# A change to a kernel

A Trainium2 kernel in raw Bass. Each change is traced through the code before it is run; then its result is given, and at the end why.

## The inputs

The reference program's inputs, by name, type and shape:

~~~text
x: float32 [256, 1024]
src: int32 [8192]
dst: int32 [8192]
L0_gnn_W_hh: float32 [2048, 1024]
L0_gnn_b_hh: float32 [1024]
L0_gnn_W_oo: float32 [2048, 1024]
L0_gnn_b_oo: float32 [1024]
L0_gnn_W_ho: float32 [2048, 1024]
L0_gnn_b_ho: float32 [1024]
L0_gnn_W_a: float32 [1024, 1]
L0_gnn_b_a: float32 [1]
L0_gnn_W_hn: float32 [2048, 1024]
L0_gnn_b_hn: float32 [1024]
L0_gnn_W_on: float32 [2048, 1024]
L0_gnn_b_on: float32 [1024]
L1_gnn_W: float32 [1024, 1024]
L1_gnn_a: float32 [1, 2048]
~~~

## The kernel

This version passes the check below. Parts that the changes do not touch are left out, as marked.

~~~python
from contextlib import ExitStack
import concourse.bass as bass
from concourse import mybir
P = 128
N = 256
D = 1024
E = 8192
NH = 64
E_HH, E_OO = 128, 640
E_ST = E_HH + E_OO
E_HO = E - E_ST
JH = E_HO // P
JS = JH // 2
JO = E_OO // P
Q = 64
NC = (N // Q) ** 2
# ... lines 17 to 20 left out
NG = 3
# ... lines 22 to 24 left out
NB = 4
# ... lines 26 to 35 left out
def gnn_two_layers(nc, x, src, dst, W_hh, b_hh, W_oo, b_oo, W_ho, b_ho, W_a, b_a, W_hn, b_hn, W_on, b_on,
                   L1_W, L1_a, out):
    ctx = ExitStack()
    with ctx:
        def sb(name, shape, dt=F32, stack=ctx):
            return stack.enter_context(nc.sbuf_tensor(name, shape, dt))
        def sem(name):
            return ctx.enter_context(nc.semaphore(name))
        x_nat = sb("x_nat", [P, 2, D])
        xT_hi = sb("xT_hi", [P, KC, N], F32R)
        xT_lo = sb("xT_lo", [P, KC, N], F32R)
        before_lows = ExitStack()
        W_raw = sb("W_raw", [P, NS, 2, D], F32, before_lows)
        before_lows.close()
        lo_in_raw = sb("lo_in_raw", [P, NS, 2, D], F32R)
        W_hi = sb("W_hi", [P, NB, D], F32R)
        W_lo = sb("W_lo", [P, NB, D], F32R)
        before_hi_w = ExitStack()
        wa_bc = sb("wa_bc", [P, D], F32, before_hi_w)
        before_hi_w.close()
        hi_w = sb("hi_w", [P, D], F32R)
        before_hi_45 = ExitStack()
        bias_bc = sb("bias_bc", [P, 2, D], F32, before_hi_45)
        before_hi_45.close()
        hi_45 = sb("hi_45", [P, 2, D], F32R)
        before_hi = ExitStack()
        b_ho_bc = sb("b_ho_bc", [P, D], F32, before_hi)
        before_hi.close()
        hi_3 = sb("hi_3", [P, D], F32R)
        ident = sb("ident", [P, P])
# ... lines 66 to 70 left out
        zero_b = sb("zero_b", [1, 512], BF16)
        st_col = sb("st_col", [P, 2, 1 + JO], I32)
        st_colf = sb("st_colf", [P, 2, 1 + JO])
        keys = sb("keys", [P, NT, 3])
        steer = sb("steer", [1, NT + LAG, 4], I32)
        st_logit = sb("st_logit", [P, 1 + JO])
        part_f = sb("part_f", [P, 3, 1 + JO])
        part_b = sb("part_b", [P, 2, 1 + JO], BF16)
        rest = sb("rest", [P, 1 + JO])
# ... lines 80 to 86 stand in the diff
        before_ends.close()
        sc = sb("sc", [P, U, 3, Q])
        junk = sb("junk", [P, D], BF16)
        small = sb("small", [P, 64])
        dots, dot_parts = (small[:, k:k + 4].rearrange("p (h k) -> p h k", h=2) for k in (34, 38))
        y_sums, less_mean, squares, rstd = (small[:, k:k + 4] for k in (46, 50, 54, 58))
        slopes = small[:, 14:16]
        eps_ln = sb("eps_ln", [P, 1])
        warm = sb("warm", [P, 2])
        deviations = sb("deviations", [P, 2])
        ba_bc = sb("ba_bc", [P, 1])
        before_sums = ExitStack()
        place_no = sb("place_no", [P, P, JS], BF16, before_sums)
        cle = sb("cle", [P, NT, NC], BF16, before_sums)
        before_sums.close()
        S_log = sb("S_log", [P, 3, 2, N])
        S_cnt = sb("S_cnt", [P, 3, 2, N])
        regions = ExitStack()
        before_A = ExitStack()
        tabs = sb("tabs", [P, 2, 2, D], F32, before_A)
        before_A.close()
        before_A2 = ExitStack()
        last_rows = sb("last_rows", [P, D], F32, before_A2)
        before_A2.close()
        A_tab = sb("A_tab", [P, 4, D], F32R, regions)
        before_rows = ExitStack()
        x_rows = sb("x_rows", [P, 2, D], F32, before_rows)
        before_rows.close()
        before_B = ExitStack()
        rows = sb("rows", [P, NR, D], F32, before_B)
        before_B.close()
        B_tab = sb("B_tab", [P, 4, D], F32R, regions)
        before_halves = ExitStack()
        hh_x = sb("hh_x", [P, 2, KC, P], F32, before_halves)
        before_halves.close()
        x_both = sb("x_both", [P, KC, 2, 2, Q], F32R, regions)
        before_hi_01 = ExitStack()
        st_oh = sb("st_oh", [P, 2, 1 + JO, N], BF16, before_hi_01)
        st_scr = sb("st_scr", [P, 2, 3, N], BF16, before_hi_01)
        sort = ExitStack()
# ... lines 127 to 131 left out
        totals = sb("totals", [P, 2, NC], F32, sort)
# ... lines 133 to 141 left out
        ranks = ExitStack()
        cls_oh = sb("cls_oh", [P, NC, JH], BF16, ranks)
        gate = sb("gate", [P, NC, JH], BF16, ranks)
        ranks.close()
        tile_val = sb("tile_val", [P, JS, 2, NT], BF16, sort)
        sort.close()
        before_hi_01.close()
# ... lines 149 to 151 left out
        hi_2 = sb("hi_2", [P, D], F32R, regions)
        regions.close()
        last = ExitStack()
        PT = sb("PT", [P, 2, N], F32, last)
        zT_hi = sb("zT_hi", [P, KC, N], F32R, last)
        zT_lo = sb("zT_lo", [P, KC, N], F32R, last)
        z_both = sb("z_both", [P, KC, 2, 2, Q], F32R, last)
        x1 = sb("x1", [P, 2, D], F32, last)
        h1 = sb("h1", [P, 2, D], F32, last)
        y1 = sb("y1", [P, 2, D], F32, last)
        y2 = sb("y2", [P, 2, D], F32, last)
        bn_parts = sb("bn_parts", [Q, 2, D], F32R, last)
        pick_f = sb("pick_f", [Q, P + Q], F32, last)
        pick = sb("pick", [Q, P + Q], F32R, last)
        last.close()
        bn_rows = y2[0:Q]
        hi_apart = [hi_01[:, 0, :], hi_01[:, 1, :], hi_2[:], hi_3[:], hi_45[:, 0, :], hi_45[:, 1, :]]
        hi_early = [hi_2[:], hi_3[:], hi_w[:], oh[:].rearrange("p a b c -> p (a b c)")]
        soft = junk[:].bitcast(F32)
        tab_dram = [nc.dram_tensor(f"table{k}_scratch", [N, D], F32, kind="Internal").ap() for k in range(2)]
        key_dram = nc.dram_tensor("key_rows_scratch", [2, NT, P], U8, kind="Internal").ap()
        ps = ctx.enter_context(nc.psum_tensor("ps", [P, 4096], F32))
        G0, G1 = ps[:, 0:2048], ps[:, 2048:4096]
        def flat(T, a=0, b=KC):
            return T[:, a:b, :].rearrange("p c n -> p (c n)")
        def row_of(t):
            return rows[:, t - 1, :] if t <= NR else last_rows[:]
        def bank(b):
            return ps[:, b * 512:(b + 1) * 512]
# ... lines 181 to 196 left out
        lo_pool = sem("lo_pool")
        chunk_used = sem("chunk_used")
        pool_done = sem("pool_done")
        dve_done = sem("dve_done")
        setup_done = sem("setup_done")
        pe_step = sem("pe_step")
        act_step = sem("act_step")
# ... lines 204 to 229 left out
        update_order = [("hn", 0), ("on", 0), ("hn", 2), ("on", 2), ("on", 4), ("hn", 4), ("on", 6), ("hn", 6), ("hn", 8),
                        ("hn", 10), ("on", 8), ("hn", 12), ("on", 10), ("hn", 14), ("on", 12), ("on", 14)]
        stream += [(name, W_hn if name == "hn" else W_on, k) for name, k in update_order]
        stream += [("l1", L1_W, k) for k in range(0, KC, 2)]
        chunks = [(name, k + i) for name, _, k in stream for i in range(2)]
        END = {"ooA": 8, "ooB": 16, "hoA": 30, "hh": 40, "hoB": 48, "hn": 76, "upd": 80, "h1": 88}
        UX = END["hoB"] + 2 * NB + 2
        def by_pool(n):
            return END["hoB"] <= n < UX
        def split(n):
            return chunks[n][0] != "hh"
        def late(n):
# ... lines 242 to 250 stand in the diff
            return (len(in_ring(n)) - 1) % NB
        def halves(n):
            in_place = lo_in_raw[:, n // 2 % NS, n % 2, :]
            if late(n):
                return (hi_early[n - END["upd"]] if apart(n) else W_hi[:, ring(n), :]), in_place
            if apart(n):
# ... lines 257 to 271 stand in the diff
        def act_at(s):
            return ACT_STAGES.index(s) + 1
        def dve_at(s):
            return DVE_STAGES.index(s) + 1
        block = ctx.enter_context(nc.Block())
        @block.sync
        def _(sp):
            def x_half(k):
                own = slice(k * D // 2, (k + 1) * D // 2)
                sp.dma_start(x_nat[:, :, own], x[:, own].rearrange("(h p) d -> p h d", p=P)).then_inc(x_in[k], 16)
            x_half(0)
            for n, (name, W, k) in enumerate(stream):
                if n >= NS:
                    last_of = 2 * (n - NS) + 1
                    if not split(last_of) or apart(last_of):
                        sp.wait_ge(chunk_used, last_of + 1)
# ... lines 288 to 302 left out
            sp.dma_start(out[0:P, :], y2[:, 0, :]).then_inc(out_in, 16)
            sp.wait_ge(dve_step, dve_at("out1"))
            sp.dma_start(out[P:N, 0:512], y2[:, 1, 0:512]).then_inc(out_in, 16)
            sp.wait_ge(out_in, 48)
        @block.gpsimd
        def _(pool):
            mine = [0]
            def link(ins):
                mine[0] += 1
                ins.then_inc(pool_done, 1)
                pool.wait_ge(pool_done, mine[0])
            ga = nc.gpsimd
            exact = dict(allow_small_or_imprecise_dtypes=True)
            ga.memset(eps_ln[:], EPS_LN).then_inc(eps_made, 1)
            link(ga.memset(ident[:], 0.0))
            ga.affine_select(out=ident[:], in_=ident[:], compare_op=ALU.not_equal, fill=1.0, base=0, pattern=[[-1, P]],
                             channel_multiplier=1).then_inc(ident_made, 1)
            ga.iota(irow[:], pattern=[[1, N + 1]], base=0, channel_multiplier=0, **exact).then_inc(pool_done, 1)
            ga.memset(gate[:], 1.0).then_inc(pool_done, 1)
            ga.memset(tri[:], 1.0).then_inc(pool_done, 1)
            ga.memset(ones_b[:], 1.0).then_inc(pool_done, 1)
            ga.memset(ones_f[:], 1.0).then_inc(pool_done, 1)
            ga.memset(zero_b[:], 0.0).then_inc(pool_done, 1)
            pool.wait_ge(pool_done, 7)
            mine[0] = 7
            link(ga.affine_select(out=tri[:], in_=tri[:], compare_op=ALU.is_gt, fill=0.0, base=0,
                                  pattern=[[1, P]], channel_multiplier=-1))
            link(ga.memset(gate[:, :, 0:1], 0.0))
            for q in range(2):
                link(ga.iota(pcol[q * Q:(q + 1) * Q, 0:1], pattern=[[0, 1]], base=1, channel_multiplier=1, **exact))
            link(ga.tensor_scalar(pcol[:, 1:2], pcol[:, 0:1], -1.0, None, ALU.mult))
            ga.nop().then_inc(setup_done, 1)
# ... lines 335 to 338 left out
            def lows(a, b):
                for n in range(a, b):
                    if by_pool(n):
                        pool.wait_ge(hi_made, hi_count(n))
                        hi, lo = halves(n)
                        ga.tensor_tensor(lo, W_raw[:, n // 2 % NS, n % 2, :], hi.bitcast(F32), ALU.subtract) \
                          .then_inc(lo_pool, 1)
# ... lines 346 to 348 left out
            def add_targets(t):
                pool.wait_ge(sources_in[t - 1], 16)
                pool.indirect_dma_start(row_of(t), None, tab_dram[1], bass.IndirectOffsetOnAxis(st_col[:, 1, t:t + 1], 0),
                                        compute_op=ALU.add).then_inc(rows_in[t - 1], 16)
# ... lines 353 to 358 left out
            def ends(t):
# ... lines 360 to 362 left out
                link(ga.tensor_tensor(pair, irow[:, 1:Q + 1].unsqueeze(1).unsqueeze(1).broadcast_to([P, 2, 2, Q]),
                                      keys[:, t:t + 2, 0:2].unsqueeze(3).broadcast_to([P, 2, 2, Q]), ALU.subtract))
                ga.tensor_scalar(pair, pair, 0.0, None, ALU.is_equal).then_inc(ends_made, 1)
# ... lines 366 to 368 left out
            for a, b in ((0, 2), (2, NT)):
                if a:
                    pool.wait_ge(chunk_used, END["hh"])
# ... lines 372 to 374 left out
            for q in range(2):
                for i, part in enumerate((xT_hi, xT_lo) if q == 0 else (xT_lo, xT_hi)):
                    ga.tensor_copy(x_both[:, :, q, i, :], part[:, :, q * Q:(q + 1) * Q]).then_inc(both_made, 1)
            for t in range(0, NT, 2):
                ends(t)
                if t % 6 == 2 and 8 <= t <= 62:
                    lows(END["hoB"] + t // 6 - 1, END["hoB"] + t // 6)
            pool.wait_ge(gathered, NL)
# ... lines 383 to 388 stand in the diff
            pool.wait_ge(pe_step, pe_at("x1T1"))
            ga.tensor_scalar(x1[:], x1[:], -1.0, None, ALU.add).then_inc(x1_less_one, 1)
        @block.scalar
        def _(act):
            sa = nc.scalar
            for k, v in enumerate((src, dst)):
                act.dma_start(edges[:, k, :], v[E_ST:E].rearrange("(p j) -> p j", p=P)).then_inc(edges_in, 16)
            for k, v in enumerate((src, dst)):
# ... lines 397 to 399 left out
            sa.copy(warm[:, 0:1], eps_ln[:])
            def high(n):
                act.wait_ge(w_in[n // 2 % NS], 16 * (n // 2 // NS + 1))
                if len(in_ring(n)) > NB and not apart(n):
                    act.wait_ge(chunk_used, in_ring(n)[-1 - NB] + 1)
                sa.copy(halves(n)[0], W_raw[:, n // 2 % NS, n % 2, :]).then_inc(hi_made, 1)
            def highs(a, b):
                for n in range(a + NB, min(b + NB, len(chunks))):
                    high(n)
            def x_high(k):
                act.wait_ge(pe_step, pe_at(f"xT{k}"))
                sa.copy(flat(xT_hi, 4 * k, 4 * k + 4), G0[:, k * D:(k + 1) * D]).then_inc(act_step, 1)
            def places(k):
                own = slice(k * Q, (k + 1) * Q)
                sa.copy(place_no[:, own, :], irow[:, own].unsqueeze(2).broadcast_to([P, Q, JS])).then_inc(places_made, 1)
            def static_distances(a, b):
                for t in range(a, b):
                    for k in range(2):
                        sa.activation(st_oh[:, k, t, :], irow[:, 0:N], ACT.Abs, bias=st_colf[:, k, t:t + 1], scale=-1.0) \
                          .then_inc(st_dist_made, 1)
            def static_onehots(k):
                act.wait_ge(st_dist_made, 2 * (1 + JO))
                sa.activation(st_oh[:, k, :, :], st_oh[:, k, :, :], ACT.Relu, bias=1.0, scale=-1.0).then_inc(st_oh_made, 1)
            x_high(0)
            high(0)
            x_high(1)
            high(1)
            high(2)
            high(3)
            act.wait_ge(setup_done, 1)
            places(0)
            high(4)
            places(1)
            for n in range(5, 10):
                high(n)
            act.wait_ge(pe_step, pe_at("x_rowsT"))
            sa.copy(hh_x[:].rearrange("p k c n -> p (k c n)"), G0).then_inc(act_step, 1)
            high(10)
            high(11)
            act.wait_ge(dve_step, dve_at("ooA_out"))
            act.dma_start(tab_dram[0].rearrange("(h p) d -> p h d", p=P), tabs[:, 0, :, :]).then_inc(tabs_out[0], 16)
            high(12)
            static_distances(0, 2)
            high(13)
            static_distances(2, 4)
            high(14)
            static_distances(4, 6)
            high(15)
            static_onehots(0)
            high(16)
            static_onehots(1)
            for n in (17, 20, 21):
                high(n)
            act.wait_ge(chunk_used, END["ooB"])
            sa.copy(tabs[:, 1, :, :].rearrange("p h d -> p (h d)"), G0).then_inc(act_step, 1)
            act.wait_ge(act_step, act_at("ooB_out"))
# ... lines 456 to 458 left out
            def take(T, kind, b):
                sa.copy(T[:, kind, :, :].rearrange("p h n -> p (h n)"), bank(b)).then_inc(act_step, 1)
# ... lines 461 to 464 left out
            def table_high(tab, acc, a, b, f=0, width=D):
                for q in range(a, b):
                    r = (q % 2) * Q
                    sa.copy(tab[0:Q, q, f:f + width], acc[r:r + Q, (q // 2) * D + f:(q // 2) * D + f + width]) \
# ... lines 469 to 472 left out
            table_high(A_tab, G1, 0, 4)
            for n in range(END["hh"], END["hh"] + NB + 2):
                high(n)
# ... lines 476 to 479 left out
            for n in range(END["hh"] + NB + 2, END["hoB"]):
                high(n)
            act.wait_ge(pe_step, pe_at("hoB_0"))
            table_high(B_tab, G1, 0, 2)
            act.wait_ge(pe_step, pe_at("hoB_1"))
            table_high(B_tab, G1, 2, 4, 0, D // 2)
            act.wait_ge(chunk_used, END["hoB"])
            table_high(B_tab, G1, 2, 4, D // 2, D // 2)
            def distance(j):
                sa.activation(oh_dist[:, j % 2, :, :], key_rows[:, :, 2 * j * P:2 * (j + 1) * P], ACT.Abs,
                              bias=pcol[:, 1:2]).then_inc(dist_made, 1)
            def onehot(j):
# ... lines 492 to 494 left out
                sa.activation(oh[:, j % 2, :, :], oh_dist[:, j % 2, :, :], ACT.Relu, bias=1.0, scale=-1.0) \
                  .then_inc(oh_made, 1)
            def scale_ends(t):
                act.wait_ge(ends_made, t // 2 + 1)
                act.wait_ge(reduced, t + 1)
                sa.activation(sc[:, t % U, 2, :], sc[:, t % U, 1, :], ACT.Copy, scale=keys[:, t, 2:3]) \
# ... lines 501 to 506 left out
            for j in range(1, NT // 2):
# ... lines 508 to 510 left out
                if j % 3 == 2 and END["hoB"] + j // 3 < UX:
                    high(END["hoB"] + j // 3)
# ... lines 513 to 515 left out
            for t in range(NT - 4, NL):
                scale_ends(t)
            act.wait_ge(gathered, NL)
            for k, b in enumerate((b_hn, b_on)):
                act.dma_start(bn_rows[:, k, :], b.partition_broadcast(Q)).then_inc(biases_in, 16)
            act.wait_ge(scattered, 1 + JO + NL)
            for q in range(2):
                ins = sa.copy(S_cnt[q * Q:(q + 1) * Q, 2, :, :],
                              G0[0:Q, 0:D].rearrange("p (h q n) -> p q h n", h=2, n=N)[:, q, :, :])
# ... lines 525 to 530 stand in the diff
            high(UX + 1)
            act.wait_ge(dve_step, dve_at("maxima"))
            for h in range(2):
                sa.activation(S_log[:, :, h, :], S_log[:, :, h, :], ACT.Exp, bias=small[:, h:h + 1]) \
                    .then_inc(act_step, 1)
            high(UX + 2)
            high(UX + 3)
            for s in range(2):
                act.wait_ge(pe_step, pe_at(f"zT{s}"))
                sa.copy(flat(zT_hi, 4 * s, 4 * s + 4), G0[:, 0:D]).then_inc(act_step, 1)
                act.wait_ge(act_step, act_at(f"zT{s}"))
                for q in range(2):
                    ins = sa.copy(z_both[:, 4 * s:4 * s + 4, q, q, :],
                                  zT_hi[:, 4 * s:4 * s + 4, q * Q:(q + 1) * Q])
                ins.then_inc(act_step, 1)
                highs(UX + 2 * s, UX + 2 * s + 2)
            act.wait_ge(chunk_used, UX)
            for k in range(2):
                act.dma_start(bias_bc[:, k, :], L1_a[0, k * D:(k + 1) * D].partition_broadcast(P)) \
                   .then_inc(biases_in, 16)
# ... lines 551 to 561 stand in the diff
            def root(a, b, nth):
                act.wait_ge(squared, nth)
                sa.activation(deviations[:, a:b], squares[:, a:b], ACT.Sqrt, bias=eps_ln[:, 0:1], scale=1.0 / D) \
                    .then_inc(act_step, 1)
            def x1_high(h, a, b, stage_of):
                act.wait_ge(pe_step, pe_at(stage_of))
# ... lines 568 to 591 stand in the diff
            def powers(h):
                sa.activation(PT[:, h, :], G0[:, 0:N], ACT.Exp, bias=dots[:, h, 1:2], scale=-1.0)
                sa.activation(y2[:, 1, h * N:(h + 1) * N], G0[:, 0:N], ACT.Exp, bias=slopes[:, h:h + 1], scale=-SLOPE) \
                    .then_inc(act_step, 1)
            act.wait_ge(dve_step, dve_at("dots0"))
            h_copy(0, 0, D)
            act.wait_ge(dve_step, dve_at("dots1a"))
            h_copy(1, 0, 512)
            act.wait_ge(pe_step, pe_at("albc"))
            powers(0)
            act.wait_ge(dve_step, dve_at("dots1"))
            powers(1)
            h_copy(1, 512, D)
            def positive(h, a, b):
                sa.activation(y1[:, h, a:b], G1[:, h * D + a:h * D + b], ACT.Relu).then_inc(act_step, 1)
            def exponential(h, a, b):
                sa.activation(y2[:, h, a:b], G1[:, h * D + a:h * D + b], ACT.Exp, scale=small[:, 6 + h:7 + h]) \
                    .then_inc(act_step, 1)
            act.wait_ge(pe_step, pe_at("hp0"))
# ... lines 611 to 613 left out
            for part, (a, b) in ((1, (0, 512)), (2, (512, D))):
                act.wait_ge(pe_step, pe_at(f"hp{part}"))
# ... lines 616 to 619 left out
            deviation(0, h1[:, 0, :])
            root(0, 1, 3)
            act.wait_ge(dve_step, dve_at("mean3"))
            deviation(1, h1[:, 1, :])
            root(1, 2, 4)
            act.wait_ge(dve_step, dve_at("scale3"))
            sa.activation(y2[:, 1, 512:D], y1[:, 1, 512:D], ACT.Identity, bias=small[:, 10:11], scale=rstd[:, 1:2]) \
                .then_inc(act_step, 1)
            act.wait_ge(act_step, act_at("out3"))
            act.dma_start(out[P:N, 512:D], y2[:, 1, 512:D]).then_inc(out_in, 16)
        @block.vector
        def _(dve):
            v = nc.vector
            mine = [0]
            def link(ins):
                mine[0] += 1
                ins.then_inc(dve_done, 1)
                dve.wait_ge(dve_done, mine[0])
            said = [0]
            def stage(name):
                assert DVE_STAGES[said[0]] == name, name
                said[0] += 1
                v.nop().then_inc(dve_step, 1)
            def low(n):
                if not by_pool(n):
                    dve.wait_ge(hi_made, hi_count(n))
                    hi, lo = halves(n)
                    v.tensor_tensor(lo, W_raw[:, n // 2 % NS, n % 2, :], hi.bitcast(F32), ALU.subtract).then_inc(lo_made, 1)
            def lows(a, b):
                for n in range(a, b):
                    low(n)
            def x_low(k):
                own = (4 * k, 4 * k + 4)
                dve.wait_ge(act_step, act_at(f"xT{k}"))
                link(v.tensor_tensor(flat(xT_lo, *own), G0[:, k * D:(k + 1) * D], flat(xT_hi, *own).bitcast(F32),
# ... lines 655 to 690 left out
            dve.wait_ge(pe_step, pe_at("totals"))
# ... lines 692 to 717 left out
            dve.wait_ge(chunk_used, END["ooA"])
# ... lines 719 to 747 left out
            dve.wait_ge(pe_step, pe_at("perm0"))
# ... lines 749 to 753 left out
            def oo_logit(t):
                dve.wait_ge(rows_in[t - 1], 16)
                link(v.scalar_tensor_tensor(junk[:], row_of(t), 0.0, wa_bc[:], ALU.max, ALU.mult,
                                            accum_out=st_logit[:, t:t + 1]))
            def hh_logit():
                acc = G0[:, 0:D]
                dve.wait_ge(chunk_used, END["hh"])
                link(v.tensor_tensor(acc, acc, bias_bc[:, 0, :], ALU.add))
                link(v.scalar_tensor_tensor(junk[:], acc, 0.0, wa_bc[:], ALU.max, ALU.mult,
                                            accum_out=st_logit[:, 0:1]))
# ... lines 764 to 804 left out
            dve.wait_ge(pe_step, pe_at("perm1"))
# ... lines 806 to 808 left out
            dve.wait_ge(pe_step, pe_at("keysT"))
# ... lines 810 to 813 left out
            dve.wait_ge(act_step, act_at("C_hh"))
# ... lines 815 to 818 left out
            dve.wait_ge(chunk_used, END["hoA"])
# ... lines 820 to 827 left out
            dve.wait_ge(act_step, act_at("C_oo"))
# ... lines 829 to 832 left out
            low(END["hh"] + 2)
            static_operands(3, 2)
            static_operands(4, 3)
            low(END["hh"] + 3)
            static_operands(5, 4)
            static_operands(0, JO)
            lows(END["hh"] + NB, END["hoB"])
            for kind, sums in ((1, "L_oo"), (0, "L_hh")):
                dve.wait_ge(act_step, act_at(sums))
# ... lines 842 to 845 left out
            low_quarter(B_tab, G1, 4, 0, 2)
            low_quarter(B_tab, G1, 6, 2, 4, 0, D // 2)
            low_quarter(B_tab, G1, 8, 2, 4, D // 2, D // 2)
            stage("hoB_lo")
            def reduce_tile(t):
                acc = ps[:, (1 + (t + 2) % NG) * D:(2 + (t + 2) % NG) * D]
                dve.wait_ge(gathered, t + 1)
                v.scalar_tensor_tensor(acc, acc, 0.0, wa_bc[:], ALU.max, ALU.mult,
                                       accum_out=keys[:, t, 2:3]).then_inc(reduced, 1)
# ... lines 855 to 857 left out
            for q in range(2):
                link(v.tensor_copy(S_log[q * Q:(q + 1) * Q, 2, :, :],
                                   G0[Q:P, 0:D].rearrange("p (h q n) -> p q h n", h=2, n=N)[:, q, :, :]))
            dve.wait_ge(act_step, act_at("counts"))
# ... lines 862 to 866 left out
            for h in range(2):
                dve.wait_ge(act_step, act_at(f"soft{h}"))
                link(v.tensor_tensor(S_log[:, :, h, :], S_log[:, :, h, :], S_cnt[:, :, h, :], ALU.mult))
                link(v.tensor_tensor(S_log[:, 0, h, :], S_log[:, 0, h, :], S_log[:, 1, h, :], ALU.add))
                link(v.scalar_tensor_tensor(S_log[:, 0, h, :], S_log[:, 0, h, :], 1.0, S_log[:, 2, h, :],
                                            ALU.mult, ALU.add, accum_out=small[:, 4 + h:5 + h]))
            link(v.tensor_scalar(small[:, 6:8], small[:, 4:6], 0.0, None, ALU.is_equal))
            link(v.tensor_tensor(small[:, 4:6], small[:, 4:6], small[:, 6:8], ALU.add))
# ... lines 875 to 878 left out
            dve.wait_ge(pe_step, pe_at("PT"))
            link(v.tensor_copy(PT[:].rearrange("p h n -> p (h n)"), bank(0)))
            stage("PT")
            lows(UX, UX + NB)
            for s in range(2):
                dve.wait_ge(act_step, act_at(f"zT{s}"))
                own = (4 * s, 4 * s + 4)
                link(v.tensor_tensor(flat(zT_lo, *own), G0[:, 0:D], flat(zT_hi, *own).bitcast(F32), ALU.subtract))
                for q in range(2):
                    of = (slice(None), slice(*own), slice(q * Q, (q + 1) * Q))
                    link(v.tensor_copy(z_both[:, slice(*own), q, 1 - q, :], zT_lo[of]))
                dve.wait_ge(act_step, act_at(f"both{s}"))
                stage(f"zT{s}")
                lows(UX + NB + 2 * s, UX + NB + 2 * s + 2)
                if s == 0:
                    link(v.tensor_tensor(bn_parts[Q // 2:Q], bn_rows[Q // 2:Q], bn_parts[Q // 2:Q].bitcast(F32),
                                         ALU.subtract))
# ... lines 896 to 908 stand in the diff
            def inverse(a, b, name):
                dve.wait_ge(act_step, act_at(name))
                link(v.reciprocal(rstd[:, a:b], deviations[:, a:b]))
            def normalise(dest, part, h):
                link(v.tensor_scalar(dest, part, less_mean[:, h:h + 1], rstd[:, h:h + 1], ALU.add, ALU.mult))
            def x1_low(h, a, b, name):
                dve.wait_ge(act_step, act_at(name))
                own = slice(h * P, (h + 1) * P)
                link(v.tensor_tensor(xT_lo[:, a:b, own],
# ... lines 918 to 948 stand in the diff
            def source_dots(h):
                link(v.tensor_scalar(y2[:, 0, h * P:(h + 1) * P], ident[:], dots[:, h, 0:1], None, ALU.mult))
            dve.wait_ge(less_target, 1)
            dve.wait_ge(pe_step, pe_at("h_0"))
            for k in range(2):
                dot(0, k, 0, D, dots[:, 0, k:k + 1])
            link(v.tensor_scalar(slopes[:, 0:1], dots[:, 0, 1:2], SLOPE, None, ALU.mult))
            stage("dots0")
            source_dots(0)
            dve.wait_ge(pe_step, pe_at("h_1"))
            for k in range(2):
                dot(1, k, 0, 512, dot_parts[:, 0, k:k + 1])
            stage("dots1a")
            dve.wait_ge(chunk_used, END["h1"])
            for k in range(2):
                dot(1, k, 512, D, dot_parts[:, 1, k:k + 1])
                link(v.tensor_tensor(dots[:, 1, k:k + 1], dot_parts[:, 0, k:k + 1], dot_parts[:, 1, k:k + 1], ALU.add))
                if k == 0:
                    source_dots(1)
                    stage("al")
            link(v.tensor_scalar(slopes[:, 1:2], dots[:, 1, 1:2], SLOPE, None, ALU.mult))
            stage("dots1")
            for h in range(2):
                dve.wait_ge(act_step, act_at(f"exp{h}"))
                link(v.tensor_tensor(PT[:, h, :], PT[:, h, :], y2[:, 1, h * N:(h + 1) * N], ALU.min))
                link(v.tensor_tensor(PT[:, h, :], PT[:, h, :], S_cnt[:, 0, h, :], ALU.mult))
                stage(f"ET{h}")
            dve.wait_ge(pe_step, pe_at("sums"))
            link(v.tensor_scalar(small[:, 4:6], G0[:, 512:512 + 2 * 512].rearrange("p (h n) -> p h n", h=2)[:, :, 0],
                                 EPS_L1, None, ALU.add))
            link(v.reciprocal(small[:, 6:8], small[:, 4:6]))
            stage("row_sums")
            def elu_and_add(h, a, b, exp, relu, total):
                own = slice(a, b)
                dve.wait_ge(act_step, act_at(exp))
                link(v.scalar_tensor_tensor(y2[:, h, own], y2[:, h, own], 1.0, x1[:, h, own], ALU.min, ALU.add))
                dve.wait_ge(act_step, act_at(relu))
                link(v.scalar_tensor_tensor(y1[:, h, own], y1[:, h, own], small[:, 6 + h:7 + h], y2[:, h, own],
                                            ALU.mult, ALU.add, accum_out=total))
            dve.wait_ge(x1_less_one, 1)
            elu_and_add(0, 0, D, "h_exp0", "h_relu0", y_sums[:, 0:1])
            mean(0, "mean2")
            elu_and_add(1, 0, 512, "h_exp1", "h_relu1", y_sums[:, 2:3])
            elu_and_add(1, 512, D, "h_exp2", "h_relu2", y_sums[:, 3:4])
            link(v.tensor_tensor(y_sums[:, 1:2], y_sums[:, 2:3], y_sums[:, 3:4], ALU.add))
            mean(1, "mean3")
            inverse(0, 1, "sd2")
            normalise(y2[:, 0, :], y1[:, 0, :], 0)
# ... lines 997 to 1000 left out
            normalise(y2[:, 1, 0:512], y1[:, 1, 0:512], 1)
            stage("out1")
        @block.tensor
        def _(pe):
            mm = nc.tensor.matmul
            said = [0]
            def stage(ins, name):
                assert PE_STAGES[said[0]] == name, name
                said[0] += 1
                ins.then_inc(pe_step, 1)
            def split_chunk(n):
                pe.wait_ge(lo_pool if by_pool(n) else lo_made, lo_count(n, by_pool(n)))
                return halves(n)
            def dense(a, b, acc, hi, lo, blocks, first, end):
                for n in range(a, b):
# ... lines 1016 to 1023 left out
                    ins.then_inc(chunk_used, 1)
# ... lines 1025 to 1028 left out
            def last_of_hoB():
                for m, columns in ((0, (0, 512)), (1, (0,)), (1, (512,))):
                    for n in range(END["hh"] + NB, END["hoB"]):
# ... lines 1032 to 1038 left out
                        if columns == (512,):
                            ins.then_inc(chunk_used, 1)
# ... lines 1041 to 1051 left out
            def hh_dense(a, b):
                for n in range(a, b):
# ... lines 1054 to 1058 left out
                    ins.then_inc(chunk_used, 1)
# ... lines 1060 to 1085 left out
            pe.wait_ge(dve_step, dve_at("xT0"))
# ... lines 1087 to 1093 left out
            pe.wait_ge(dve_step, dve_at("totals"))
# ... lines 1095 to 1099 left out
            x_dense(6, END["ooA"], G1, 0, END["ooA"])
            pe.wait_ge(act_step, act_at("hh_x"))
            x_dense(END["ooA"], END["ooB"], G0)
            pe.wait_ge(dve_step, dve_at("ooA_out"))
            hoA_dense(16, 18)
            pe.wait_ge(act_step, act_at("ooB_out"))
# ... lines 1106 to 1111 left out
            for k in range(2):
                ins = nc.tensor.transpose(bank(3)[0:NT, k * P:(k + 1) * P], key_col[:, k, :], ident[:])
            stage(ins, "keysT")
# ... lines 1115 to 1123 left out
            hoB = (G1, END["hh"], END["hoB"])
            x_dense(END["hh"], END["hh"] + 1, *hoB)
            pe.wait_ge(act_step, act_at("C_hh"))
# ... lines 1127 to 1134 left out
            x_dense(END["hh"] + 3, END["hh"] + NB, *hoB)
            last_of_hoB()
            pe.wait_ge(act_step, act_at("L_hh"))
# ... lines 1138 to 1143 left out
            def gather(t, sq, dq):
# ... lines 1145 to 1147 left out
                acc = ps[:, (1 + (t + 2) % NG) * D:(2 + (t + 2) % NG) * D]
                for k, (tab, q) in enumerate(((A_tab, sq), (B_tab, dq))):
                    for n in range(2):
                        ins = mm(acc[:, n * 512:(n + 1) * 512], oh[:, t // 2 % 2, k, t % 2 * P:(t % 2 + 1) * P],
# ... lines 1152 to 1154 left out
            def scatter(t, column):
                pe.wait_ge(scaled, t + 1)
                ins = mm(G0[:, bass.ds(column.with_bounds(min_val=0, max_val=15 * Q), Q)],
                         sc[:, t % U, 1:3, :].rearrange("p r n -> p (r n)"), sc[:, t % U, 0, :],
                         start=False, stop=False, skip_group_check=True)
                ins.then_inc(scattered, 1)
            for t in range(NL):
                of_source, of_target, column, _ = load(t)
                if t == 0:
                    pe.wait_ge(dve_step, dve_at("hoB_lo"))
# ... lines 1165 to 1170 stand in the diff
                    (hi, lo, both), c = ((xT_hi, xT_lo, x_both), (zT_hi, zT_lo, z_both))[k // KC], k % KC
                    W1, W0 = split_chunk(n)
                    first, final = k == 0, k == 2 * KC - 1
                    if n == END["hoB"] + 2:
                        pe.wait_ge(reduced, NL)
                    q = 0 if name == "hn" else 1
                    acc = ps[:, (2 + 2 * q) * 512:(4 + 2 * q) * 512]
                    if 0 in parts:
                        for f in range(0, D, 512):
                            for W in (W1, W0):
                                ins = mm(acc[:, f:f + 512], both[:, c, q, :, :].rearrange("p k n -> p (k n)"),
                                         W[:, f:f + 512], start=first and W is W1, stop=final and W is W0)
                        if parts == (0,) and n == END["upd"] - 1:
                            stage(ins, "q1")
                    if q == 1 and 1 in parts:
                        for part, Ws in ((hi, (W1, W0)), (lo, (W1,))):
                            for f in range(0, D, 512):
# ... lines 1188 to 1193 stand in the diff
            pe.wait_ge(reduced, NL - (NL + 1) % NG)
            update(END["hoB"], END["hoB"] + 2)
            for t in range(NL - LAG, NL):
                scatter(t, load(t + LAG)[2])
            update(END["hoB"] + 2, UX - 1)
            pe.wait_ge(dve_step, dve_at("P"))
            for hs in range(2):
                for hd in range(2):
                    ins = nc.tensor.transpose(bank(0)[:, hs * N + hd * P:hs * N + (hd + 1) * P],
                                              S_log[:, 0, hd, hs * P:(hs + 1) * P], ident[:])
            stage(ins, "PT")
            update(UX - 1, UX)
            pe.wait_ge(dve_step, dve_at("PT"))
            for s in range(2):
                if s == 1:
                    pe.wait_ge(dve_step, dve_at("zT0"))
                for c in range(4):
                    for hs in range(2):
                        d = 4 * s + c
                        ins = mm(G0[:, c * N:(c + 1) * N], x_nat[:, hs, d * P:(d + 1) * P], PT[:, hs, :],
                                 start=(hs == 0), stop=(hs == 1))
                stage(ins, f"zT{s}")
                update(UX + 3 * s, UX + 3 * s + 3)
                if s == 1:
                    pe.wait_ge(dve_step, dve_at("parts"))
                    for acc, k, columns in ((G0[:, D:2 * D], 0, slice(Q, Q + P)), (G1[:, 0:D], 1, slice(Q, Q + P)),
                                            (G1[:, D:2 * D], 1, slice(0, P))):
                        for f in range(0, D, 512):
                            mm(acc[:, f:f + 512], pick[:, columns], bn_parts[:, k, f:f + 512], start=False, stop=False,
                               skip_group_check=True)
            update(UX + 6, 70)
# ... lines 1225 to 1230 stand in the diff
                for c in range(a, b):
                    ins = nc.tensor.transpose(G0[:, h * D + c * P:h * D + (c + 1) * P], x1[:, h, c * P:(c + 1) * P],
                                              ident[:])
                stage(ins, name)
            def keep_busy(times):
                for _ in range(times):
                    mm(bank(3), zT_hi[:, 0, 0:P], flat(zT_hi, 0, 2), start=True, stop=True, skip_group_check=True)
            def h_chunk(n, m, columns):
                W1, W0 = split_chunk(n)
                c = n - END["upd"]
                for part, Ws in ((xT_hi, (W1, W0)), (xT_lo, (W1,))):
                    for f in columns:
                        for W in Ws:
                            ins = mm(G1[:, m * D + f:m * D + f + 512], part[:, c, m * P:(m + 1) * P], W[:, f:f + 512],
                                     start=(c == 0 and part is xT_hi and W is W1), stop=(c == KC - 1 and part is xT_lo))
                return ins
            pe.wait_ge(dve_step, dve_at("mean0"))
            keep_busy(6)
            transpose_x1(0, 0, KC // 2, "x1_0a", "x1T0a")
            keep_busy(9)
            pe.wait_ge(dve_step, dve_at("x1T0a"))
            for n in range(END["upd"], END["h1"]):
                if n == END["upd"] + KC // 2:
                    pe.wait_ge(dve_step, dve_at("x1T0b"))
                ins = h_chunk(n, 0, (0, 512))
                if n == END["h1"] - 1:
                    stage(ins, "h_0")
                if n == END["upd"] + 1:
                    transpose_x1(0, KC // 2, KC, "x1_0b", "x1T0b")
                if n == END["upd"] + 3:
                    transpose_x1(1, 0, KC, "x1_1", "x1T1")
            pe.wait_ge(dve_step, dve_at("x1T1"))
            for n in range(END["upd"], END["upd"] + NB):
                h_chunk(n, 1, (0, 512)).then_inc(chunk_used, 1)
            for n in range(END["upd"] + NB, END["h1"]):
                ins = h_chunk(n, 1, (0,))
            stage(ins, "h_1")
            for n in range(END["upd"] + NB, END["h1"]):
                h_chunk(n, 1, (512,)).then_inc(chunk_used, 1)
            keep_busy(5)
            pe.wait_ge(dve_step, dve_at("al"))
            stage(mm(G0[:, 0:N], ones_f[:], y2[:, 0, 0:N], start=True, stop=True), "albc")
            keep_busy(8)
            def hp(hs, n, hd):
                return mm(G1[:, hs * D + n * 512:hs * D + (n + 1) * 512], PT[:, hd, hs * P:(hs + 1) * P],
                          h1[:, hd, n * 512:(n + 1) * 512], start=(hd == 0), stop=(hd == 1))
            for hd in range(2):
                pe.wait_ge(dve_step, dve_at(f"ET{hd}"))
                for hs in range(2):
                    ins = mm(bank(1 + hs)[:, 0:1], PT[:, hd, hs * P:(hs + 1) * P], ones_f[:, 0:1],
# ... lines 1281 to 1283 left out
                for n in range(2):
                    if hd and n:
                        pe.wait_ge(act_step, act_at("h1_1"))
# ... lines 1287 to 1309 left out
~~~

## The check

Each version is built for the chip and then run in the instruction-level simulator with its race detector on. The run must end, and the outputs must be finite and agree with the reference within bounds. A version can fail by a data race, a semaphore race, a deadlock, NaN or inf, wrong values, a read of memory that it has not written, or a refusal by the build. The simulator fills memory that was never written with NaN and refuses most reads of bytes that still belong to an earlier tile.

## Change 1, to the kernel above

~~~diff
--- before.py
+++ after.py
@@ -80,7 +80,11 @@
         before_oh = ExitStack()
         tile_oh = sb("tile_oh", [P, JS, NT], BF16, before_oh)
         before_oh.close()
-        oh_dist = sb("oh_dist", [P, 2, 2, 2 * P], BF16)
+        before_shift = ExitStack()
+        oh_dist = sb("oh_dist", [P, 2, 2, 2 * P], BF16, before_shift)
+        before_shift.close()
+        shift_f = sb("shift_f", [P, 2 * P])
+        shift = sb("shift", [P, 2 * P], F32R)
         oh = sb("oh", [P, 2, 2, 2 * P], F32R)
         before_ends = ExitStack()
         cum = sb("cum", [P, NC, JH], F32, before_ends)
@@ -242,9 +246,8 @@
             return n >= END["upd"]
         def apart(n):
             return END["hoB"] + NB <= n < UX or END["upd"] <= n < END["upd"] + 4
-        made = list(range(END["upd"] - 2)) + [END["upd"] + i for i in (0, 1, -2, -1)] + list(range(END["upd"] + 2, END["h1"]))
         def hi_count(n):
-            return sum(split(m) for m in made[:made.index(n) + 1])
+            return sum(split(m) for m in range(n + 1))
         def in_ring(n):
             return [m for m in range(n + 1) if split(m) and not apart(m)]
         def ring(n):
@@ -257,15 +260,15 @@
                 return hi_apart[n - END["hoB"] - NB], in_place
             return W_hi[:, ring(n), :], W_lo[:, ring(n), :]
         def lo_count(n, pool):
-            return sum(split(m) and by_pool(m) == pool for m in made[:made.index(n) + 1])
-        PE_STAGES = ["xT0", "xT1", "totals", "x_rowsT", "perm0", "perm1", "keysT", "hoB_0", "hoB_1", "PT", "zT0", "zT1", "q1",
+            return sum(split(m) and by_pool(m) == pool for m in range(n + 1))
+        PE_STAGES = ["xT0", "xT1", "totals", "x_rowsT", "perm0", "perm1", "keysT", "hoB_0", "hoB_1", "PT", "zT0", "zT1", "q1", "shift0", "shift1",
                      "x1T0a", "x1T0b", "x1T1", "h_0", "h_1", "albc", "sums", "hp0", "hp1", "hp2"]
         ACT_STAGES = ["xT0", "xT1", "hh_x", "ooB_out", "C_hh", "C_oo", "L_oo", "L_hh", "counts", "parts", "soft0", "soft1", "zT0", "both0", "zT1",
                       "both1", "q0_low", "q1_low", "sd0", "x1T0a", "sd1", "x1T0b", "x1T1", "h1_0", "h1_1a",
                       "exp0", "exp1", "h1_1", "h_exp0", "h_relu0", "h_exp1", "h_relu1", "h_exp2", "h_relu2", "sd2", "sd3", "out3"]
         DVE_STAGES = ["xT0", "xT1", "tot", "totals", "columns", "ooA_out", "placed0", "placed1", "keys", "key_u8", "hoA_b",
                       "hoA_lo", "hoB_lo", "maxima", "P", "PT", "zT0", "parts",
-                      "zT1", "mean0", "x1_0a", "mean1", "x1T0a", "x1_0b", "x1_1", "x1T0b", "x1T1", "dots0", "dots1a", "al", "dots1",
+                      "zT1", "mean0", "x1_0a", "x1T0a", "x1_0b", "mean1", "x1_1", "x1T0b", "x1T1", "dots0", "dots1a", "al", "dots1",
                       "ET0", "ET1", "row_sums", "mean2", "mean3", "out0", "scale3", "out1"]
         def pe_at(s):
             return PE_STAGES.index(s) + 1
@@ -383,6 +386,8 @@
             link(ga.memset(pick_f[:], 0.0))
             for r in (0, Q // 2):
                 link(ga.memset(pick_f[r:r + 1, 0:P], 1.0))
+            link(ga.memset(shift_f[0:Q, :], 0.0))
+            link(ga.tensor_copy(shift_f[0:Q, Q:P], ident[0:Q, 0:Q]))
             ga.nop().then_inc(pick_made, 1)
             pool.wait_ge(biases_in, 112)
             ga.tensor_scalar(bias_bc[:, 1, :], bias_bc[:, 1, :], -1.0, None, ALU.mult).then_inc(less_target, 1)
@@ -525,6 +530,7 @@
             ins.then_inc(act_step, 1)
             act.wait_ge(pick_made, 1)
             sa.copy(pick[:], pick_f[:])
+            sa.copy(shift[0:Q, :], shift_f[0:Q, :])
             act.wait_ge(biases_in, 80)
             sa.copy(bn_parts[:], bn_rows).then_inc(act_step, 1)
             high(UX)
@@ -551,11 +557,7 @@
             def warm_up(func, to):
                 sa.activation(warm[:, to:to + 1], eps_ln[:, 0:1], func)
             warm_up(ACT.Sqrt, 0)
-            highs(UX + 4, END["upd"] - NB - 2)
-            high(END["upd"])
-            high(END["upd"] + 1)
-            high(END["upd"] - 2)
-            high(END["upd"] - 1)
+            highs(UX + 4, END["upd"] - NB)
             def deviation(h, waste):
                 sa.activation(waste, y1[:, h, :], ACT.Square, bias=less_mean[:, h:h + 1], accum_out=squares[:, h:h + 1]) \
                     .then_inc(squared, 1)
@@ -568,24 +570,26 @@
                 sa.copy(xT_hi[:, a:b, h * P:(h + 1) * P],
                         G0[:, h * D + a * P:h * D + b * P].rearrange("p (c n) -> p c n", n=P)).then_inc(act_step, 1)
             act.wait_ge(chunk_used, END["hn"])
-            sa.copy(y2[0:Q, 0, :], G0[Q:P, D:2 * D]).then_inc(act_step, 1)
+            sa.copy(bn_parts[:, 0, :], G0[Q:P, D:2 * D]).then_inc(act_step, 1)
+            high(END["upd"])
             act.wait_ge(pe_step, pe_at("q1"))
-            sa.copy(y2[Q:P, 0, :], G1[0:Q, 0:D]).then_inc(act_step, 1)
+            sa.copy(bn_parts[:, 1, :], G1[0:Q, 0:D]).then_inc(act_step, 1)
+            high(END["upd"] + 1)
             high(END["upd"] + 2)
-            high(END["upd"] + 3)
             act.wait_ge(dve_step, dve_at("mean0"))
             deviation(0, x1[:, 0, :])
             root(0, 1, 1)
+            high(END["upd"] + 3)
             high(END["upd"] + 4)
             x1_high(0, 0, KC // 2, "x1T0a")
+            high(END["upd"] + 5)
+            high(END["upd"] + 6)
             act.wait_ge(dve_step, dve_at("mean1"))
             deviation(1, x1[:, 1, :])
             root(1, 2, 2)
-            high(END["upd"] + 5)
             x1_high(0, KC // 2, KC, "x1T0b")
+            high(END["upd"] + 7)
             x1_high(1, 0, KC, "x1T1")
-            high(END["upd"] + 6)
-            high(END["upd"] + 7)
             warm_up(ACT.Exp, 1)
             def h_copy(h, a, b):
                 sa.copy(h1[:, h, a:b], G1[:, h * D + a:h * D + b]).then_inc(act_step, 1)
@@ -896,13 +900,10 @@
                     stage("parts")
             link(v.tensor_tensor(S_cnt[:, 0, :, :], S_cnt[:, 0, :, :], S_cnt[:, 1, :, :], ALU.add))
             link(v.tensor_tensor(S_cnt[:, 0, :, :], S_cnt[:, 0, :, :], S_cnt[:, 2, :, :], ALU.add))
-            lows(UX + NB + 4, END["upd"] - 2)
-            lows(END["upd"], END["upd"] + 2)
-            lows(END["upd"] - 2, END["upd"])
-            def merge(acc, part, rows_of):
-                link(v.tensor_tensor(acc, acc, part, ALU.add))
-                link(v.scalar_tensor_tensor(y1[rows_of, 0, :], acc, 0.0, x_nat[rows_of, 0, :], ALU.max, ALU.add,
-                                            accum_out=y_sums[rows_of, 0:1]))
+            lows(UX + NB + 4, END["upd"])
+            def residual(acc, rows_of, h):
+                link(v.scalar_tensor_tensor(y1[rows_of, h, :], acc[rows_of, :], 0.0, x_nat[rows_of, h, :], ALU.max, ALU.add,
+                                            accum_out=y_sums[rows_of, h:h + 1]))
             def mean(h, name):
                 link(v.tensor_scalar(less_mean[:, h:h + 1], y_sums[:, h:h + 1], -1.0 / D, None, ALU.mult))
                 stage(name)
@@ -918,31 +919,31 @@
                                      G0[:, h * D + a * P:h * D + b * P].rearrange("p (c n) -> p c n", n=P),
                                      xT_hi[:, a:b, own].bitcast(F32), ALU.subtract))
                 stage(name)
-            dve.wait_ge(act_step, act_at("q0_low"))
-            merge(G0[0:Q, D:2 * D], y2[0:Q, 0, :], slice(0, Q))
-            dve.wait_ge(act_step, act_at("q1_low"))
-            merge(G1[Q:P, 0:D], y2[Q:P, 0, :], slice(Q, P))
+            dve.wait_ge(pe_step, pe_at("shift0"))
+            residual(G0[:, D:2 * D], slice(0, Q), 0)
+            low(END["upd"])
+            dve.wait_ge(pe_step, pe_at("shift1"))
+            residual(G1[:, 0:D], slice(Q, P), 0)
             mean(0, "mean0")
-            low(END["upd"] + 2)
+            low(END["upd"] + 1)
             inverse(0, 1, "sd0")
             normalise(x1[:, 0, 0:512], y1[:, 0, 0:512], 0)
             stage("x1_0a")
-            dve.wait_ge(chunk_used, END["upd"])
-            link(v.scalar_tensor_tensor(y1[:, 1, :], G1[:, D:2 * D], 0.0, x_nat[:, 1, :], ALU.max, ALU.add,
-                                        accum_out=y_sums[:, 1:2]))
-            mean(1, "mean1")
+            low(END["upd"] + 2)
             x1_low(0, 0, KC // 2, "x1T0a")
-            low(END["upd"] + 3)
             normalise(x1[:, 0, 512:D], y1[:, 0, 512:D], 0)
             stage("x1_0b")
+            dve.wait_ge(chunk_used, END["upd"])
+            residual(G1[:, D:2 * D], slice(0, P), 1)
+            mean(1, "mean1")
+            low(END["upd"] + 3)
+            low(END["upd"] + 4)
             inverse(1, 2, "sd1")
             normalise(x1[:, 1, :], y1[:, 1, :], 1)
             stage("x1_1")
-            low(END["upd"] + 4)
             x1_low(0, KC // 2, KC, "x1T0b")
-            low(END["upd"] + 5)
+            lows(END["upd"] + 5, END["h1"])
             x1_low(1, 0, KC, "x1T1")
-            lows(END["upd"] + 6, END["h1"])
             def dot(h, k, a, b, total):
                 link(v.scalar_tensor_tensor(y1[:, h, a:b], G1[:, h * D + a:h * D + b], 1.0, bias_bc[:, k, a:b],
                                             ALU.mult, ALU.mult, accum_out=total))
@@ -1165,6 +1166,12 @@
                 gather(t, of_source, of_target)
                 if t >= LAG:
                     scatter(t - LAG, column)
+            def add_lows(q):
+                pe.wait_ge(act_step, act_at(f"q{q}_low"))
+                for f in range(0, D, 512):
+                    ins = mm(ps[:, (2 + 2 * q) * 512 + f:(3 + 2 * q) * 512 + f], shift[0:Q, (1 - q) * Q:(1 - q) * Q + P],
+                             bn_parts[:, q, f:f + 512], start=False, stop=False, skip_group_check=True)
+                stage(ins, f"shift{q}")
             def update(a, b, parts=(0, 1)):
                 for n in range(a, b):
                     name, k = chunks[n]
@@ -1188,6 +1195,8 @@
                                 for W in Ws:
                                     ins = mm(G1[:, D + f:D + f + 512], part[:, c, P:N], W[:, f:f + 512],
                                              start=first and part is hi and W is W1, stop=final and part is lo)
+                            if parts == (1,) and n == END["hn"] and part is hi:
+                                add_lows(1)
                     if 1 in parts:
                         ins.then_inc(chunk_used, 1)
             pe.wait_ge(both_made, 4)
@@ -1225,6 +1234,7 @@
             pe.wait_ge(dve_step, dve_at("zT1"))
             update(70, END["hn"])
             update(END["hn"], END["upd"], (0,))
+            add_lows(0)
             update(END["hn"], END["upd"], (1,))
             def transpose_x1(h, a, b, ready, name):
                 pe.wait_ge(dve_step, dve_at(ready))
~~~

### Trace

1. Hunks in order.
 - SBUF: `oh_dist` goes into a closed stack, and `shift_f` and `shift` are placed at its address.
 - Counts: `made` goes, so `hi_count` and `lo_count` count in index order.
 - Stage lists: PE gains `shift0`, `shift1`; DVE moves `mean1` after `x1_0b`.
 - Pool: fills `shift_f[0:Q]` before `pick_made`.
 - ACT: copies `shift`; highs 66..79 become sequential; the low halves go to `bn_parts`; highs 80..87 are respaced.
 - DVE: `merge` becomes `residual`, with `low` calls reordered.
 - PE: `add_lows(q)` is added, writing banks 2,3 and 4,5.

2. Space. `oh_dist` is 2·2·256·2 = 2048 bytes per partition. `shift_f` is 256·4 = 1024 and `shift` is 1024. The sum is 2048, so `oh` keeps its address and the total does not grow.

3. Is `oh_dist` dead when `shift_f` is written? Its readers are the `onehot` activations, which increment `oh_made`. The Pool memsets follow `pool.wait_ge(gathered, NL)`. PE's gather reads `oh`; its wait on `oh_made` is in left-out lines. Is the last pair gathered? 7424 edges in 16 classes make at most 73 tiles, and `range(NT - 4, NL)` puts NL near NT, though both constants are left out. With 73 and 74, gather 72 uses the last pair. ACT's write of `shift` comes later on the same FIFO queue, also after `scattered`. No race shows.

4. Who fills `shift`? `ga.memset(shift_f[0:Q, :], 0.0)` and the copy of `ident[0:Q, 0:Q]` into columns 64..127 are each inside `link`, which waits for completion, and the nop for `pick_made` follows. ACT waits on `pick_made` and copies all 256 columns of rows 0..63. PE reads only `shift[0:Q, ...]`. Its `q0_low` wait is on a later ACT instruction, and the ACT queue is strict FIFO, so the copy is complete. Every byte read is written.

5. Values of the shift matmul.
 - q=0: lhsT is columns 64..191, so output row m<64 takes `bn_parts[m]` and rows 64..127 take zero. The target is `ps[:, 1024+f:1536+f]`, banks 2,3, which is `G0[:, D:2D]`. There the low rows are 64..127, and ACT copied `G0[Q:P, D:2 * D]`.
 - q=1: columns 0..127 put row k at output row 64+k, in banks 4,5. `x_both` holds lo first for q=1, so the low rows are 0..63, as ACT copies.

 The residuals then read rows 0..63 and 64..127. All of this matches.

6. Does `start=False` add? The Trainium skill's PSUM page says a matmul without `first_mm` adds where the bit is set. The `both` matmuls write 128 rows of every column in those banks, and no later `start` hits them before the addition. The final `stop` clears nothing. The sum is right.

7. Precision: `bn_parts` is F32R, where the removed path went through fp32 `y2`. For q=0 only the lo product is rounded, which is tiny. For q=1 the bias was added with `pick[:, Q:Q+P]`, whose ones fall on output rows 0..63, so the bias lies in the low rows and is rounded too. The loss is one F32R rounding of bias plus lo. How large the bias and bounds are is not printed; a small bias loses very little. This stays a slight doubt.

8. Is `bn_parts` free when overwritten? Its earlier readers are the pick matmuls, issued before `update(UX + 6, 70)`. ACT waits `chunk_used` 76, incremented by later matmuls, and matmuls complete in order. The second half is written after `q1`, later still. Does `hi_2` (chunk 80) share bytes with `bn_parts`, now live longer? The lines that place `hi_2` are partly left out. But chunk 54 already sits in `hi_2` while ACT first writes `bn_parts` with no wait on chunk 54's use. In a version that passes the race detector the two must therefore be disjoint.

9. PSUM bank conflicts.
 - ACT reads banks 2,3 while PE runs `update(END["hn"], END["upd"], (0,))` on banks 4,5.
 - `add_lows(0)` waits `q0_low` before writing 2,3.
 - ACT reads 4,5 after `q1`, while PE writes 2,3 or 6,7; `add_lows(1)` waits `q1_low`.
 - DVE reads 2,3 after `shift0` and 4,5 after `shift1`, while PE is on 6,7 or 4,5, then on 6,7.
 - `keep_busy` on bank 3 and the transposes wait for `mean0`, after both residuals.
 - The residual on banks 6,7 waits `chunk_used` 80; PE rewrites them only after DVE `x1T1`.

10. Stage order.
 - PE issues `q1` (chunk 79, parts (0,)), `shift0`, then `shift1` inside chunk 76 of parts (1,), then `x1T0a`. It agrees with the list.
 - DVE runs mean0, x1_0a, x1T0a, x1_0b, mean1, x1_1, x1T0b, x1T1, as listed.
 - ACT runs q0_low, q1_low, sd0, x1T0a, sd1, x1T0b, x1T1, as listed.

 `add_lows` has its own `ins`, and the lo part then resets `update`'s `ins` before `chunk_used`.

11. Counts.
 - `highs(UX + 4, END["upd"] - NB)` with UX=58 runs 66..79; the earlier calls cover 58..65. Then come 80; 81,82; 83,84; 85,86; 87, in index order.
 - DVE lows run 66..79, 80, 81, 82, 83,84, then 85..87, also in order.
 - The left-out earlier highs were under an identity `made` below 78.

 No wait can be met by the wrong chunk.

12. Could the engines wait in a circle?
 - `high(79)` needs `chunk_used` 76 (ring member 75), and PE reaches that without chunk 79.
 - PE's parts (0,) needs lows to 79, which DVE issues before waiting `shift0`.
 - `high(80)` precedes ACT's wait for `q1`. Its input slot depends on older chunks; NS and part of SP's waits are left out.
 - `add_lows(1)` needs `q1_low`, which needs only `q1` and `high(80)`.
 - DVE `low(80)` before `shift1` needs only `high(80)`.
 - `high(84)` needs `chunk_used` 77, which PE gives after `q1_low`.
 - ACT waits `mean1` after `x1T0a`, and DVE needs only that `x1T0a`, `chunk_used` 80 and low 82 to get there.
 - PE's `x1T0b` needs lows 80, 81 and `x1_0b`; `x1T1` needs lows 82, 83 and `x1_1`; low 83 needs `high(83)`, issued before `x1T0a`.
 - Lows 85..87 need `high(87)`, after ACT's `x1T0b`, which PE supplies before chunk 84.

 No cycle is found.

13. Overwrites by moved highs: 80..83 write `hi_2`, `hi_3`, `hi_w` and `oh`, now later than before, so no earlier reader is exposed. Ring slots for 84..87 wait for 76..79, whose `chunk_used` comes in the second pass, after both uses.

14. Operand legality: the new matmuls have both F32R operands at partitions 0..63 and 512 output columns in one bank. The ACT copies read PSUM at partition 64 or 0 and write SBUF. `residual` has one PSUM tensor and one SBUF tensor with equal row ranges. Pool touches only SBUF.

15. Forecast: a pass is expected. The riskiest new access is ACT's overwrite of `bn_parts`, closed by `act.wait_ge(chunk_used, END["hn"])` on one side and `pe.wait_ge(act_step, act_at(f"q{q}_low"))` on the other. Residual doubt goes to the F32R rounding of the q=1 bias, then to left-out SP waits.

Verdict before the run: it passes the check (chance of passing: 86 in 100).

### Result

The version passed the check.

## Why change 1 passed

A near version failed with a data race:

~~~text
RaceCondition: Single-core race (core 0)
READ(hi_2) without proper synchronization with prior op WRITE(shift_f) which is Pool instruction #126, but this READ is only synchronized with Pool instructions through #122.
Prior Instruction I-415 :  PL Memset wait:S[pool_done]>=52 out=[dt.float32@shift_f_set:[[192, 64], [1, 192]]] mode=Const constant=0  update:S[pool_done]++1
Current Instruction I-5604 :  PE Matmult wait:S[lo_pool]>=7 out=[dt.float32@ps_set+2048:[[4096, 128], [1, 512]]] in=[dt.float32r@hi_2_set:[[1024, 128], [1, 512]], dt.float32r@x_both_set+640:[[2048, 128], [1, 128]]] start_tensor_calc=False stop_tensor_calc=False tile_size=(128, 128) tile_position=(0, 0) 
~~~

From that version to this one:

~~~diff
--- before.py
+++ after.py
@@ -81,5 +81,9 @@
         tile_oh = sb("tile_oh", [P, JS, NT], BF16, before_oh)
         before_oh.close()
-        oh_dist = sb("oh_dist", [P, 2, 2, 2 * P], BF16)
+        before_shift = ExitStack()
+        oh_dist = sb("oh_dist", [P, 2, 2, 2 * P], BF16, before_shift)
+        before_shift.close()
+        shift_f = sb("shift_f", [P, 2 * P])
+        shift = sb("shift", [P, 2 * P], F32R)
         oh = sb("oh", [P, 2, 2, 2 * P], F32R)
         before_ends = ExitStack()
@@ -164,6 +168,4 @@
         pick_f = sb("pick_f", [Q, P + Q], F32, last)
         pick = sb("pick", [Q, P + Q], F32R, last)
-        shift_f = sb("shift_f", [Q, P + Q], F32, last)
-        shift = sb("shift", [Q, P + Q], F32R, last)
         last.close()
         bn_rows = y2[0:Q]
@@ -385,6 +387,6 @@
             for r in (0, Q // 2):
                 link(ga.memset(pick_f[r:r + 1, 0:P], 1.0))
-            link(ga.memset(shift_f[:], 0.0))
-            link(ga.tensor_copy(shift_f[:, Q:P], ident[0:Q, 0:Q]))
+            link(ga.memset(shift_f[0:Q, :], 0.0))
+            link(ga.tensor_copy(shift_f[0:Q, Q:P], ident[0:Q, 0:Q]))
             ga.nop().then_inc(pick_made, 1)
             pool.wait_ge(biases_in, 112)
@@ -529,5 +531,5 @@
             act.wait_ge(pick_made, 1)
             sa.copy(pick[:], pick_f[:])
-            sa.copy(shift[:], shift_f[:])
+            sa.copy(shift[0:Q, :], shift_f[0:Q, :])
             act.wait_ge(biases_in, 80)
             sa.copy(bn_parts[:], bn_rows).then_inc(act_step, 1)
@@ -1168,5 +1170,5 @@
                 pe.wait_ge(act_step, act_at(f"q{q}_low"))
                 for f in range(0, D, 512):
-                    ins = mm(ps[:, (2 + 2 * q) * 512 + f:(3 + 2 * q) * 512 + f], shift[:, (1 - q) * Q:(1 - q) * Q + P],
+                    ins = mm(ps[:, (2 + 2 * q) * 512 + f:(3 + 2 * q) * 512 + f], shift[0:Q, (1 - q) * Q:(1 - q) * Q + P],
                              bn_parts[:, q, f:f + 512], start=False, stop=False, skip_group_check=True)
                 stage(ins, f"shift{q}")
~~~

The easiest place to break was where `shift_f` and `shift` live. Pool fills `shift_f` right after `pool.wait_ge(gathered, NL)`, while PE still has late chunks to multiply, so the bytes must already be dead.

The passing version opens `before_shift` around `oh_dist` and closes it. The two new tensors, 1024 bytes per partition each, then fill exactly its 2048. The last use of `oh_dist` is as input of the `onehot` activations. Their output feeds the gathers, so the `gathered` wait covers them (the `oh_made` wait itself is left out).

The near version allocated `shift_f = sb("shift_f", [Q, P + Q], F32, last)`, in the stack that reuses bytes of `regions`. There it lay over `hi_2`. Chunk 54 sits in `hi_2`: 52 is the first apart chunk, and counted from 48 it is the seventh, matching `S[lo_pool]>=7`. PE multiplies it in `update(END["hoB"] + 2, UX - 1)`, after the gathers. The message shows the Pool memset I-415, instruction #126, against the PE read I-5604, ordered with Pool only through #122.

The deciding rule, from the message: two accesses to shared bytes by different engines, one of them a write, need a synchronizing chain, and `gathered` says nothing about later reads of `hi_2`.

The trace in hindsight. The forecast was right. Step 3 decided it: it asked whether `oh_dist` is dead and closed on `gathered`. It rested on left-out `NT`, `NL` and the `oh_made` wait; its 73 tiles recount correctly. Step 8 reached `hi_2` and chunk 54, but only for `bn_parts`, inferred from the passing kernel because the addresses are partly left out. The near run shows that this chunk was the hazard for `shift_f`, placed after `pick` in `last`. Steps 11 and 12 recount: highs 66..79, `chunk_used` 76 for chunk 79 and 77 for chunk 84. No step's conclusion is false; step 8 only leaves out one earlier reader of `bn_parts`, the DVE subtract, which PE's wait for `parts` puts before the pick matmuls. The run settles the doubts on F32R rounding of the q=1 bias and on left-out SP waits for the simulator; on a chip, not run.

To carry over. When a change adds a scratch tensor filled while other engines still run, find whose bytes its allocation stack reuses, and check that the writer's wait covers the last reader of those bytes, not merely an earlier phase.
